# A change to a kernel

A Trainium2 kernel in raw Bass. Each change is traced through the code before it is run; then its result is given, and at the end why.

## The inputs

The reference program's inputs, by name, type and shape:

~~~text
L0_attn_x: float32 [32, 256, 128]
L0_attn_W_qkv: float32 [384, 128]
L0_attn_W_out: float32 [128, 128]
L0_ffn_wqkv: float32 [2, 128, 1536]
L0_ffn_q_scale: float32 [2, 64]
L0_ffn_k_scale: float32 [2, 64]
L0_ffn_wo: float32 [2, 512, 128]
L0_ffn_ln_g: float32 [2, 128]
L0_ffn_ln_b: float32 [2, 128]
L0_ffn_w1: float32 [2, 128, 682]
L0_ffn_b1: float32 [2, 682]
L0_ffn_w2: float32 [2, 341, 128]
L0_ffn_b2: float32 [2, 128]
~~~

## The kernel

This version passes the check below. Parts that the changes do not touch are left out, as marked.

~~~python
import numpy as np
from contextlib import ExitStack
import concourse.bass as bass
from concourse import mybir
F32 = mybir.dt.float32
F32R = mybir.dt.float32r
BF16 = mybir.dt.bfloat16
ALU = mybir.AluOpType
ACT = mybir.ActivationFunctionType
AX = mybir.AxisListType
SEQS, T, D = 32, 256, 128
TILES = T // 128
EPS = 1e-5
MASKED = -1e30
HA, DA = 16, 8
CHUNKS = HA // 4
SCALE_A = float(np.float32(1.0) / np.sqrt(np.float32(DA)))
HB, DB, WINDOW = 8, 64, 64
# ... lines 19 to 23 left out
def live(seq):
    return not isinstance(seq, int) or 0 <= seq < SEQS
def count(seq, per_seq, unit=0):
    return seq * per_seq + unit + 1
def landed(seq, parity):
    return seq * 8 + (16 - 8 * parity)
def masked_max(nc, neg_max, scores, mask):
    return nc.vector.tensor_tensor_reduce(out=scores, in0=scores, in1=mask, scale=-1.0, scalar=-MASKED, op0=ALU.add,
                                          op1=ALU.min, accum_out=neg_max)
def build(nc, t, out):
    with ExitStack() as ctx:
        def sb(name, shape, dt=F32):
            return ctx.enter_context(nc.sbuf_tensor(name, shape, dt))
        quad = ctx.enter_context(nc.psum_tensor("quad", [128, 4, 512], F32))
        banks = [quad[:, i, :] for i in range(4)]
        banks += [ctx.enter_context(nc.psum_tensor(f"bank{i}", [128, 512], F32)) for i in range(4, 8)]
        m = dict(
            xa=sb("xa", [128, SEQS * TILES, D]),
            z=sb("z", [128, SEQS * TILES, D]),
            ident=sb("ident", [128, 128]),
# ... lines 44 to 50 stand in the diff
        constants(nc, ctx, t, window, mlp)
        with nc.Fori(0, DEPTH) as layer:
            window_stage(nc, t, m, quad, banks, window, layer)
            mlp_stage(nc, t, m, banks, mlp, layer, out)
def constants(nc, ctx, t, window, mlp):
    loaded = ctx.enter_context(nc.semaphore("const_loaded"))
    names = ("rope", "head_sum", "mask_q", "mask_k", "head_row")
    with nc.Block() as block:
        @block.sync
        def _(sp):
            for name in names:
                sp.dma_start(window[name][:], t["b_" + name]).then_inc(loaded, 16)
            sp.wait_ge(loaded, 16 * len(names))
        @block.vector
        def _(dve):
            nc.vector.memset(window["hT"][64:128, 0:1], 0.0)
            dve.wait_ge(loaded, 16 * len(names))
# ... lines 68 to 74 stand in the diff
            return ctx.enter_context(nc.sbuf_tensor("a_" + name, shape, dt))
        def sem(name):
            return ctx.enter_context(nc.semaphore("a_" + name))
        w_qk = sb("w_qk", [128, 4, 128])
        w_v = sb("w_v", [128, 128])
# ... lines 80 to 86 stand in the diff
        sel = sb("sel", [128, 2, 2, CHUNKS, 128], F32R)
        ones = sb("ones", [128, 32])
# ... lines 89 to 100 left out
        qk = sb("qk", [128, 2, T])
        qk_hi = sb("qk_hi", [128, 2, T], F32R)
# ... lines 103 to 109 stand in the diff
        neg_maxT = [sb(f"neg_maxT{i}", [3 * HA, T], BF16) for i in range(2)]
        probs = sb("probs", [128, 8, 384])
# ... lines 112 to 117 stand in the diff
        x_in = [sem("x_in0"), sem("x_in1")]
        const_set = sem("const_set")
# ... lines 120 to 130 left out
        z_set = sem("z_set")
        xT_mm = sem("xT_mm")
        xT_set = sem("xT_set")
        qk_mm = sem("qk_mm")
        swap_mm = sem("swap_mm")
        v_mm = sem("v_mm")
# ... lines 137 to 144 left out
        s_mm = sem("s_mm")
        max_set = sem("max_set")
        m_step = sem("m_step")
        mT_mm = sem("mT_mm")
        mT_set = sem("mT_set")
        p_mm = sem("p_mm")
        mx_mm = sem("mx_mm")
        mx_set = sem("mx_set")
        p_exp = sem("p_exp")
# ... lines 154 to 164 left out
        LAG = 6
        def e_head(p, k):
            return (p - 1, k - LAG) if k >= LAG else (p - 2, 16 - LAG + k)
# ... lines 168 to 180 left out
        def _(sp):
            for name, dst in (("ident", ident[:]), ("identb", identb[:])):
                sp.dma_start(dst, t[name]).then_inc(const_in, 16)
            for name, dst in (("w_qk", w_qk[:]), ("w_v", w_v[:]), ("w_out", w_out[:]), ("rope_c", rope_c[:]),
                              ("rope_s", rope_s[:]), ("mask_q", mask_q[:]), ("max_rows", max_rows[:]), ("k_ones", k_ones[:]),
                              ("sel", sel_raw[:])):
                sp.dma_start(dst, t["a_" + name]).then_inc(const_in, 16)
            for s in range(2):
                sp.dma_start(xa[:, rows(s), :], x_tiles[s]).then_inc(x_in[s], 16)
            with sp.Fori(1, SEQS // 2) as i:
                for par in range(2):
                    s = i * 2 + par
                    sp.wait_ge(x_in[par], landed(s - 2, par))
                    sp.dma_start(xa[:, rows(s), :], x_tiles[bass.ds(s, 1)].rearrange("n p t d -> p (n t) d")).then_inc(x_in[par], 16)
        @block.gpsimd
        def _(pool):
            nc.gpsimd.memset(v[0][:], 0.0).then_inc(const_set, 1)
            nc.gpsimd.memset(v[1][:], 0.0).then_inc(const_set, 1)
# ... lines 199 to 205 stand in the diff
                                        base=0, channel_multiplier=-1).then_inc(p_set, 1)
            def norm_apply(s, dst, mv, rs, centred, dst_sem):
                wide = [128, TILES, D]
                pool.sem_inc(pool_held, 1)
                nc.gpsimd.tensor_tensor(dst, xa[:, rows(s), :], mv[:, :, 0:1].broadcast_to(wide), ALU.subtract).then_inc(centred, 1)
                pool.wait_ge(centred, count(s, 1))
                pool.sem_inc(pool_held, 1)
                nc.gpsimd.tensor_tensor(dst, dst, rs[:].unsqueeze(2).broadcast_to(wide), ALU.mult).then_inc(dst_sem, 1)
# ... lines 214 to 247 left out
        def _(pe):
# ... lines 249 to 251 left out
            def transpose_x(s):
# ... lines 253 to 257 left out
                for i in range(TILES):
                    last = nc.tensor.transpose(bank_7[:, i * 128:(i + 1) * 128], xn[:, i, :], ident[:])
                last.then_inc(xT_mm, 1)
            def project_qk(s, par):
# ... lines 262 to 264 left out
                for i in range(2):
                    last = nc.tensor.matmul(bank_6[:, i * T:(i + 1) * T], w_qk[:, i, :], xT[par][:], start=True, stop=True)
                last.then_inc(qk_mm, 1)
            def project_swapped(s, par):
                for i in range(2):
                    last = nc.tensor.matmul(bank_7[:, i * T:(i + 1) * T], w_qk[:, 2 + i, :], xT[par][:], start=True, stop=True)
                last.then_inc(swap_mm, 1)
            def project_v(s, par):
# ... lines 273 to 276 left out
                for i in range(TILES):
                    last = nc.tensor.matmul(bank_7[:, i * 128:(i + 1) * 128], xT[par][:, i * 128:(i + 1) * 128], w_v[:],
                                            start=True, stop=True)
                last.then_inc(v_mm, 1)
            def spread(s, c):
# ... lines 282 to 290 left out
                for i in range(2):
                    dst = bank_6[:, i * T:(i + 1) * T]
# ... lines 293 to 318 stand in the diff
                else:
                    pe.wait_ge(mx_set, count(s, 2, 0))
                for i in range(2):
                    last = nc.tensor.matmul(bank_m[:, i * T:(i + 1) * T], max_rows[:, 2 * pair + i, :], neg_maxT[par][:],
                                            start=True, stop=True)
                last.then_inc(mx_mm, 1)
            def weigh(s, c, par):
# ... lines 326 to 330 left out
                for half in range(2):
                    for kt in range(2):
                        for j in range(4):
# ... lines 334 to 337 left out
                            last = nc.tensor.matmul(dst, lhs, src, start=(kt == 0), stop=(kt == 1), skip_group_check=True)
                last.then_inc(o_mm, 1)
            def transpose_max(s):
# ... lines 341 to 346 left out
                for i in range(2):
                    last = nc.tensor.transpose(partsT[0:3 * HA, i * 128:(i + 1) * 128], parts[:, i, :], identb[:])
                last.then_inc(mT_mm, 1)
            def project_out(s, i):
# ... lines 351 to 353 left out
                elif live(s + 1):
                    pe.wait_ge(mx_set, count(s + 1, 2, 1))
                elif live(s - 1):
                    pe.wait_ge(xa_set, count(s - 1, 1))
                for c in range(CHUNKS):
                    last = nc.tensor.matmul(bank_m[:, i * 128:(i + 1) * 128], oT[:, c, i * 128:(i + 1) * 128],
                                            w_out[:, c, :], start=(c == 0), stop=(c == CHUNKS - 1))
# ... lines 361 to 371 stand in the diff
                        spread(p + 1, 0)
                    if k == 12 and live(p - 1):
# ... lines 374 to 393 left out
        def _(dve):
            dve.wait_ge(const_in, 16 * N_CONST)
            nc.vector.tensor_copy(sel[:].rearrange("p a b c n -> p (a b c n)"), sel_raw[:]).then_inc(sel_set, 1)
            def norm_stats(s, st, mv, st_sem, mv_sem, done):
# ... lines 398 to 404 left out
                for i in range(TILES):
                    dve.wait_ge(st_sem, count(s, 2, i))
# ... lines 407 to 424 stand in the diff
                nc.vector.tensor_tensor(rest2[:], rest1[:], parts[:, :, HA:2 * HA], ALU.subtract).then_inc(m_step, 1)
                dve.wait_ge(m_step, count(s, 5, 3))
                nc.vector.tensor_copy(parts[:, :, 2 * HA:3 * HA], rest2[:]).then_inc(m_step, 1)
            def set_max(s, par):
# ... lines 429 to 431 left out
                nc.vector.tensor_copy(neg_maxT[par][:], partsT[0:3 * HA, :]).then_inc(mT_set, 1)
            def add_max(s, pair, par):
                dve.wait_ge(mx_mm, count(s, 2, pair))
                q = slots[par][:, 2 * pair:2 * pair + 2, 0, :]
                nc.vector.tensor_tensor(q, q.bitcast(F32), bank_m[:].rearrange("p (a t) -> p a t", a=2), ALU.add).then_inc(mx_set, 1)
            def normalize(s, c):
# ... lines 438 to 440 left out
                nc.vector.tensor_tensor(oT[:, c, :], bank_o[:, 0:T], inv_den[:], ALU.mult).then_inc(oT_set, 1)
            def period(p, par):
                for k in range(16):
                    if k == 3 and live(p - 1):
# ... lines 445 to 451 stand in the diff
                    if k == 6 and live(p + 1):
                        dve.wait_ge(qk_mm, count(p + 1, 1))
                        if live(p):
                            dve.wait_ge(qk_set, count(p, 1))
                        nc.vector.tensor_tensor(rot_c[:], bank_6[:].rearrange("p (a t) -> p a t", a=2), rope_c[:],
                                                ALU.mult).then_inc(rot_c_set, 1)
                    if k == 7 and live(p + 1):
                        dve.wait_ge(swap_mm, count(p + 1, 1))
                        nc.vector.tensor_tensor(rot_s[:], bank_7[:].rearrange("p (a t) -> p a t", a=2), rope_s[:],
                                                ALU.mult).then_inc(rot_s_set, 1)
# ... lines 462 to 477 left out
        def _(act):
            nc.scalar.preload_act_table_set("natural_log_exp_and_others")
            act.wait_ge(const_set, 4)
            def rsqrt_var(s, mv, lv, rs, mv_sem, lv_sem, rs_sem, used):
# ... lines 482 to 485 left out
                act.wait_ge(lv_sem, count(s, 1))
                if live(s - 1):
# ... lines 488 to 497 stand in the diff
                    act.wait_ge(invd_set, count(s, 4, c - 1))
                nc.scalar.activation(log_den[:], bank_o[:, T:2 * T], ACT.Ln).then_inc(logd_set, 1)
                act.wait_ge(logd_set, count(s, 4, c))
                if c > 0 or live(s - 1):
                    act.wait_ge(oT_set, count(s, 4, c - 1))
                nc.scalar.activation(inv_den[:], log_den[:], ACT.Exp, scale=-1.0).then_inc(invd_set, 1)
# ... lines 504 to 517 stand in the diff
                    if k == 13 and live(p + 1):
                        set_slots(p + 1, 0, 1 - par)
                    if k == 14 and live(p):
                        act.wait_ge(v_mm, count(p, 1))
# ... lines 522 to 545 left out
def window_stage(nc, t, m, quad, banks, w, layer):
    z, ident, identb = m["z"], m["ident"], m["identb"]
# ... lines 548 to 550 left out
    s_ = w["sems"]
    def count(seq, per_seq, unit=0):
        return (layer * SEQS + seq) * per_seq + unit + 1
# ... lines 554 to 561 left out
    def rows(seq):
        return bass.ds(seq * TILES, TILES) if not isinstance(seq, int) else slice(seq * TILES, seq * TILES + TILES)
    UNITS = ("q heads 0-3", "k heads 0-3", "q heads 4-7", "k heads 4-7")
    with nc.Block() as block:
        @block.sync
        def _(sp):
            for name in ("w_qk", "w_v", "w_o", "scales"):
                sp.dma_start(g[name] if name in ("w_qk", "w_v") else g[name][:], t["b_" + name][bass.ds(layer, 1)].rearrange("l p n -> p (l n)")).then_inc(s_["w_in"], 16)
            def period(p, par):
                s = p + 1
                if live(s):
                    sp.wait_ge(s_["rnorm"], count(s, 1))
                    if live(s - 1):
# ... lines 575 to 581 stand in the diff
            def add_halves(s, u):
                pool.wait_ge(s_["rot"], count(s, 8, 2 * u + 1))
                if live(s - 1):
                    pool.wait_ge(s_["normed"], count(s - 1, 4, u))
                for half in range(2):
                    nc.gpsimd.tensor_tensor(g["unit"][u][:, half, :], g["rot_c"][u % 2][:, half, :],
                                            g["rot_s"][u % 2][:, 1 - half, :], ALU.add).then_inc(s_["summed"], 1)
            def period(p, par):
                if live(p + 2):
                    if live(p + 1):
                        pool.wait_ge(s_["hT_mm"], count(p + 1, 1))
                    pool.sem_inc(s_["pool_held"], 1)
                    nc.gpsimd.tensor_copy(g["z_in"][:], z[:, rows(p + 2), :]).then_inc(s_["z_in"], 1)
# ... lines 595 to 597 left out
                if live(p + 2):
                    pool.wait_ge(s_["hT_hi"], count(p + 2, 1))
                    if live(p):
                        pool.wait_ge(s_["v_mm"], count(p, 2, 1))
                    nc.gpsimd.tensor_tensor(g["hT_lo"][par][:], g["hT"][:], g["hT_hi"][par][:].bitcast(F32),
                                            ALU.subtract).then_inc(s_["hT_lo"], 1)
# ... lines 604 to 607 left out
        def _(pe):
            pe.wait_ge(s_["w_in"], 64 * (layer + 1))
# ... lines 610 to 621 stand in the diff
            def project_qk(s, u, par):
                if u == 0:
                    pe.wait_ge(s_["hT_lo"], count(s, 1))
                if u > 0 or live(s - 1):
                    pe.wait_ge(s_["rot"], count(s, 8, 2 * u - 1))
                for half in range(2):
                    dst, c = bank_6[:, half * T:(half + 1) * T], slice((2 * u + half) * 128, (2 * u + half + 1) * 128)
                    nc.tensor.matmul(dst, g["w_qk_hi"][:, c], g["hT_hi"][par][:], start=True, stop=False)
                    nc.tensor.matmul(dst, g["w_qk_hi"][:, c], g["hT_lo"][par][:], start=False, stop=False)
                    last = nc.tensor.matmul(dst, g["w_qk_lo"][:, c], g["hT_hi"][par][:], start=False, stop=True)
                last.then_inc(s_["qk_mm"], 1)
            def project_v(s, i, par):
                if i == 0 and live(s - 2):
                    pe.wait_ge(s_["logd"], count(s - 2, 2, 1))
                elif i == 1 or live(s - 1):
                    pe.wait_ge(s_["v"], count(s, 2, i - 1))
                hi, lo = (g[part][par][:, i * 128:(i + 1) * 128] for part in ("hT_hi", "hT_lo"))
                nc.tensor.matmul(bank_7[:], hi, g["w_v_hi"][:], start=True, stop=False)
                nc.tensor.matmul(bank_7[:], hi, g["w_v_lo"][:], start=False, stop=False)
# ... lines 641 to 650 stand in the diff
                                                start=(half == 0), stop=(half == 1), skip_group_check=True)
                last.then_inc(s_["ssq_mm"], 1)
# ... lines 653 to 655 left out
            def score(s, group, par):
                pe.wait_ge(s_["normed"], count(s, 4, 2 * group + 1))
                if live(s - 2 + group):
                    pe.wait_ge(s_["p"], count(s - 2 + group, 2, 1 - group))
                elif group == 1 or live(s - 1):
                    pe.wait_ge(s_["max"], count(s - 1 + group, 4, 3 - 2 * group))
                for half in range(2):
                    q, k = strips(s, group, par, 0, half), strips(s, group, par, 1, half)
                    for j in range(4):
                        nc.tensor.matmul(quad[:, j, 0:128], q[j][:, 0:128], k[j][:, 0:128], start=(half == 0), stop=False,
                                         skip_group_check=True)
                    for j in range(4):
                        nc.tensor.matmul(quad[:, j, 128:320], q[j][:, 128:256], k[j][:, 64:256], start=False, stop=False,
                                         skip_group_check=True)
                for j in range(4):
                    last = nc.tensor.matmul(quad[:, j, 0:320], identb[:], g["mask_q"][:], start=False, stop=True,
                                            skip_group_check=True)
                last.then_inc(s_["s_mm"], 1)
            def score_t(s, group, par):
                if group == 0:
                    pe.wait_ge(s_["mT"], count(s, 1))
                if live(s + 1):
                    pe.wait_ge(s_["max"], count(s + 1, 4, 2 * group + 1))
                else:
                    pe.wait_ge(s_["p"], count(s - 1 + group, 2, 1 - group))
                for half in range(2):
                    q, k = strips(s, group, par, 0, half), strips(s, group, par, 1, half)
                    for j in range(4):
                        nc.tensor.matmul(quad[:, j, 0:192], k[j][:, 0:128], q[j][:, 0:192], start=(half == 0), stop=False,
                                         skip_group_check=True)
                    for j in range(4):
                        nc.tensor.matmul(quad[:, j, 192:320], k[j][:, 128:256], q[j][:, 128:256], start=False, stop=False,
                                         skip_group_check=True)
                r = [slice(32 * j, 32 * j + 6) for j in range(4)]
                nm = g["neg_maxT"][par]
                for j in range(4):
                    nc.tensor.matmul(quad[:, j, 0:192], g["head_row"][r[j], group, :], nm[r[j], 0:192], start=False, stop=False,
                                     skip_group_check=True)
                for j in range(4):
                    nc.tensor.matmul(quad[:, j, 192:320], g["head_row"][r[j], group, :], nm[r[j], 128:256], start=False, stop=False,
                                     skip_group_check=True)
                for j in range(4):
                    last = nc.tensor.matmul(quad[:, j, 0:320], identb[:], g["mask_k"][:], start=False, stop=True,
                                            skip_group_check=True)
                last.then_inc(s_["p_mm"], 1)
            def weigh(s, group, par):
# ... lines 702 to 705 left out
                def head_tiles(dst, lhs, first):
                    for kt in range(2):
                        for j in range(4):
                            src = g["probs"][:, 4 * group + j, 192:320] if kt else g["probs"][:, 4 * group + j, 0:192]
                            last = nc.tensor.matmul(dst[32 * j:32 * j + 32, (128 if kt else 0):(256 if kt else 192)], lhs(kt, j), src,
                                                    start=(kt == 0 and first), stop=(kt == 1), skip_group_check=True)
                    return last
# ... lines 713 to 719 left out
                head_tiles(bank_o[:, T:2 * T], v_of(1), False).then_inc(s_["o_mm"], 1)
            def transpose_max(s):
# ... lines 722 to 729 stand in the diff
                last.then_inc(s_["mT_mm"], 1)
            def project_out(s, i, par):
# ... lines 732 to 737 stand in the diff
                    pe.wait_ge(s_["mT"], count(s + 1, 1))
                elif live(s - 1):
                    pe.wait_ge(s_["z_set"], count(s - 1, 1))
                for c in range(4):
                    last = nc.tensor.matmul(bank_m[:, i * 128:(i + 1) * 128], g["oT"][par][:, c, i * 128:(i + 1) * 128],
                                            g["w_o"][:, c * D:(c + 1) * D], start=(c == 0), stop=(c == 3))
                last.then_inc(s_["out_mm"], 1)
            def period(p, par):
                if live(p):
                    score(p, 0, par)
# ... lines 748 to 753 left out
                if live(p - 1):
                    score_t(p - 1, 0, 1 - par)
                if live(p):
                    project_v(p, 0, par)
                if live(p + 1):
# ... lines 759 to 770 stand in the diff
                    project_qk(p + 2, 0, par)
                if live(p - 1):
                    score_t(p - 1, 1, 1 - par)
# ... lines 774 to 780 left out
        def _(dve):
            dve.wait_ge(s_["w_in"], 64 * (layer + 1))
# ... lines 783 to 794 left out
            def row_max(s, group, par):
                dve.wait_ge(s_["s_mm"], count(s, 2, group))
                for i, cols in enumerate((slice(0, 128), slice(128, 320))):
                    nc.vector.tensor_reduce(g["row_max"][par][:, i, 4 * group:4 * group + 4], quad[:, :, cols], AX.X, ALU.max
                                            ).then_inc(s_["max"], 1)
            def cut_max(s, par):
                mx = g["row_max"][par][:].rearrange("p i (a j) -> p i j a", j=4)
                parts = g["parts"][:].rearrange("p i (j n) -> p i j n", j=4)
# ... lines 803 to 818 left out
            def set_max(s, par):
                dve.wait_ge(s_["mT_mm"], count(s, 1))
                if live(s - 2):
                    dve.wait_ge(s_["p_mm"], count(s - 2, 2, 1))
                nc.vector.tensor_copy(g["neg_maxT"][par][:], partsT).then_inc(s_["mT"], 1)
            def rotate(s, u):
                dve.wait_ge(s_["squares"], count(s, 4, u))
                if u >= 2 or live(s - 1):
                    dve.wait_ge(s_["summed"], 2 * count(s, 4, u - 2))
                src = bank_6[:].rearrange("p (a t) -> p a t", a=2)
                nc.vector.tensor_tensor(g["rot_c"][u % 2][:], src, g["tab_c"][:, u % 2], ALU.mult).then_inc(s_["rot"], 1)
                nc.vector.tensor_tensor(g["rot_s"][u % 2][:], src, g["tab_s"][:, u % 2], ALU.mult).then_inc(s_["rot"], 1)
            def clip_squares(s):
                dve.wait_ge(s_["ssq_mm"], count(s, 1))
                if live(s - 1):
                    dve.wait_ge(s_["log_norm"], count(s - 1, 1))
                nc.vector.tensor_scalar(g["ssq"][:], bank_m[:, 0:T], NORM_MIN ** 2, None, ALU.max).then_inc(s_["ssq"], 1)
            def apply_norms(s, pair, par):
                dve.wait_ge(s_["rep_in"], 64 * count(s, 1))
                dve.wait_ge(s_["summed"], 2 * count(s, 4, 2 * pair + 1))
                if live(s - 2):
                    dve.wait_ge(s_["p_mm"], count(s - 2, 2, pair))
                for side in range(2):
                    u = 2 * pair + side
                    nc.vector.tensor_tensor(g["heads"][par][u][:], g["unit"][u][:],
                                            g["rep"][u][:].unsqueeze(1).broadcast_to([128, 2, T]),
                                            ALU.mult).then_inc(s_["normed"], 1)
            def set_oT(s, group, par):
# ... lines 847 to 850 left out
                nc.vector.tensor_tensor(g["oT"][par][:, 2 * group:2 * group + 2, :], bank_o[:].rearrange("p (h t) -> p h t", h=2),
                                        g["inv_den"][:].unsqueeze(1).broadcast_to([128, 2, T]), ALU.mult).then_inc(s_["oT"], 1)
# ... lines 853 to 863 left out
            def period(p, par):
                if live(p + 1):
                    rotate(p + 1, 1)
                if live(p):
                    row_max(p, 0, par)
# ... lines 869 to 875 left out
                    rotate(p + 1, 2)
                if live(p - 3):
# ... lines 878 to 887 stand in the diff
                    set_oT(p - 1, 0, 1 - par)
                if live(p + 2):
# ... lines 890 to 897 left out
        def _(act):
# ... lines 899 to 907 left out
            def invert_den(s, group):
# ... lines 909 to 915 left out
                nc.scalar.activation(g["inv_den"][:], g["log_den"][:], ACT.Exp, scale=-1.0).then_inc(s_["invd"], 1)
            def square(s, u):
                act.wait_ge(s_["qk_mm"], count(s, 4, u))
                if live(s - 1):
                    act.wait_ge(s_["ssq_mm"], count(s - 1, 1))
                elif u == 0:
                    act.wait_ge(s_["w_lo"], 2 * (layer + 1))
                nc.scalar.activation(g["sq"][u], bank_6[:].rearrange("p (a t) -> p a t", a=2), ACT.Square).then_inc(s_["squares"], 1)
            def invert_norms(s):
                act.wait_ge(s_["ssq"], count(s, 1))
                if live(s - 1):
                    act.wait_ge(s_["rnorm"], count(s - 1, 1))
                nc.scalar.activation(g["log_ssq"][:], g["ssq"][:], ACT.Ln, scale=NORM_SHIFT ** 2).then_inc(s_["log_norm"], 1)
                act.wait_ge(s_["log_norm"], count(s, 1))
                if live(s - 1):
                    act.wait_ge(s_["rep_in"], 64 * count(s - 1, 1))
                nc.scalar.activation(g["rn"][:], g["log_ssq"][:], ACT.Exp, scale=-0.5).then_inc(s_["rnorm"], 1)
            def set_hT(s):
                act.wait_ge(s_["hT_mm"], count(s, 1))
                if live(s - 1):
                    act.wait_ge(s_["hT_lo"], count(s - 1, 1))
                nc.scalar.activation(g["hT"][0:64, :], bank_m[0:64, 0:T], ACT.Copy).then_inc(s_["hT_psum"], 1)
                nc.scalar.activation(g["hT"][64:128, 1:T], bank_m[64:128, 0:T - 1], ACT.Copy).then_inc(s_["hT_psum"], 1)
            def high_hT(s, par):
                act.wait_ge(s_["hT_psum"], count(s, 2, 1))
                if live(s - 2):
                    act.wait_ge(s_["v_mm"], count(s - 2, 2, 1))
                nc.scalar.activation(g["hT_hi"][par][:], g["hT"][:], ACT.Copy).then_inc(s_["hT_hi"], 1)
            def set_v(s, i, par):
                act.wait_ge(s_["v_mm"], count(s, 2, i))
# ... lines 946 to 948 left out
            def period(p, par):
# ... lines 950 to 961 left out
                if live(p):
                    set_v(p, 1, par)
# ... lines 964 to 973 stand in the diff
                    exp_group(p - 1, 1)
            periods(act, period)
def window_buffers(nc, ctx):
    def sb(name, shape, dt=F32):
        return ctx.enter_context(nc.sbuf_tensor("b_" + name, shape, dt))
    g = {name: sb(name, shape) for name, shape in dict(
# ... lines 980 to 982 left out
        z_in=[128, TILES, D], ssq=[128, T], log_ssq=[128, T], rn=[128, T],
        probs=[128, HB, 320], log_den=[128, T], inv_den=[128, T], hT=[128, T],
# ... lines 985 to 995 left out
    for part in ("hT_hi", "hT_lo"):
        g[part] = [sb(f"{part}{i}", [128, T], F32R) for i in range(2)]
    g["mask_q"] = sb("mask_q", [128, 320], BF16)
    g["mask_k"] = sb("mask_k", [128, 320], BF16)
    g["head_row"] = sb("head_row", [128, 2, 128], BF16)
    g["parts"] = sb("parts", [128, 2, 128], BF16)
    g["neg_maxT"] = [sb(f"neg_maxT{i}", [128, T], BF16) for i in range(2)]
    names = """w_in normed p_mm rot summed hT_mm z_in z_set ssq hT_psum hT_hi hT_lo rep_in w_hi w_lo v v_mm qk_mm squares ssq_mm mT rnorm
        max s_mm p oT den_mm o_mm cut mT_mm out_mm tables log_norm logd invd half_stats pe_held dve_held pool_held""".split()
    g["sems"] = {name: ctx.enter_context(nc.semaphore("b_" + name)) for name in names}
    return g
def mlp_stage(nc, t, m, banks, w, layer, out):
    z, xa, ident = m["z"], m["xa"], m["ident"]
    g = w
    s_ = w["sems"]
    N = SEQS * TILES
    stats, mv, rb, rb_next = m["half_stats"], g["mv"], g["rb"], g["rb_next"]
    def count(seq, per_seq, unit=0):
        return (layer * SEQS + seq) * per_seq + unit + 1
    def rows(seq):
        return bass.ds(seq * TILES, TILES) if not isinstance(seq, int) else slice(seq * TILES, seq * TILES + TILES)
    def by_tile(a):
        return a.rearrange("p (s i) -> p i s", i=TILES)
    with nc.Block() as block:
# ... lines 1020 to 1038 left out
        def _(dve):
# ... lines 1040 to 1047 left out
            means, squares = (stats[:, :, :, i:6:3].rearrange("p h n e -> p n h e") for i in (1, 2))
# ... lines 1049 to 1088 left out
    with nc.Block() as block:
# ... lines 1090 to 1094 left out
                    nc.gpsimd.tensor_tensor(g["hT_lo"][1 - par][:], g["hT"][1 - par][:], g["hT_hi"][1 - par][:].bitcast(F32),
                                            ALU.subtract).then_inc(s_["hT_lo"], 1)
# ... lines 1097 to 1122 left out
        def _(pe):
            def period(p, par):
# ... lines 1125 to 1143 left out
                if live(p - 1):
# ... lines 1145 to 1147 left out
                    for i in range(TILES):
                        for c in range(3):
                            last = nc.tensor.matmul(bank_o[:, i * D:(i + 1) * D], g["hid"][1 - par][:, c, i * 128:(i + 1) * 128],
# ... lines 1151 to 1210 left out
def mlp_buffers(nc, ctx, window):
    def sb(name, shape, dt=F32):
        return ctx.enter_context(nc.sbuf_tensor("c_" + name, shape, dt))
# ... lines 1214 to 1225 left out
    g["sems"] = {name: ctx.enter_context(nc.semaphore("c_" + name)) for name in names}
    g["sems"]["stored"] = [g["sems"]["stored0"], g["sems"]["stored1"]]
    return g
def layouts(x):
    bf = np.dtype("bfloat16")
# ... lines 1231 to 1246 left out
    for h in range(HA):
        wo[32 * (h % 4):32 * (h % 4) + DA, h // 4, :] = woT[DA * h:DA * h + DA, :]
    c["a_w_out"] = wo
    freqs = (1.0 / np.float32(10000.0) ** (np.arange(0, DA, 2, dtype=f) / DA)).astype(f)
    ang = np.outer(np.arange(T, dtype=f), freqs).astype(f)
    cos, sin = np.cos(ang).astype(f), np.sin(ang).astype(f)
    pair = (np.arange(128) % DA) // 2
    rc = cos.T[pair]
    rs = sin.T[pair] * np.where(np.arange(128) % 2 == 0, -1, 1).astype(f)[:, None]
# ... lines 1256 to 1262 stand in the diff
            for slot, part in enumerate(order):
                for d in range(DA):
# ... lines 1265 to 1268 left out
    cols = [side * inner + (4 * g + j) * DB + half * 32 + d
            for g in range(2) for side in range(2) for half in range(2) for j in range(4) for d in range(32)]
    c["b_w_qk"] = wqkv[:, :, cols]
# ... lines 1272 to 1327 left out
~~~

## The check

Each version is built for the chip and then run in the instruction-level simulator with its race detector on. The run must end, and the outputs must be finite and agree with the reference within bounds. A version can fail by a data race, a semaphore race, a deadlock, NaN or inf, wrong values, a read of memory that it has not written, or a refusal by the build. The simulator fills memory that was never written with NaN and refuses most reads of bytes that still belong to an earlier tile.

## Change 1, to the kernel above

~~~diff
--- before.py
+++ after.py
@@ -44,7 +44,7 @@
             identb=sb("identb", [128, 128], BF16),
             eps=sb("eps", [128, 1]),
         )
-        attention_stage(nc, t, m, banks)
+        attention_stage(nc, t, m, quad, banks)
         m["half_stats"] = sb("half_stats", [128, 2, SEQS * TILES, 6])
         window = window_buffers(nc, ctx)
         mlp = mlp_buffers(nc, ctx, window)
@@ -68,7 +68,7 @@
             nc.vector.memset(mlp["zeros"][:], 0.0)
             nc.vector.memset(window["ones"][:], 1.0)
             nc.vector.memset(window["parts"][:], 0.0)
-def attention_stage(nc, t, m, banks):
+def attention_stage(nc, t, m, quad, banks):
     xa, z, ident, identb, eps = (m[k] for k in ("xa", "z", "ident", "identb", "eps"))
     with ExitStack() as ctx:
         def sb(name, shape, dt=F32):
@@ -80,7 +80,7 @@
         w_out = sb("w_out", [128, CHUNKS, 128])
         rope_c = sb("rope_c", [128, 2, T])
         rope_s = sb("rope_s", [128, 2, T])
-        mask_q = sb("mask_q", [128, 3 * 128])
+        mask_q = sb("mask_q", [128, 2, 128], BF16)
         max_rows = sb("max_rows", [3 * HA, CHUNKS, 128], BF16)
         k_ones = sb("k_ones", [128, 1])
         sel_raw = sb("sel_raw", [128, 16 * 128])
@@ -103,7 +103,7 @@
         qk_lo = sb("qk_lo", [128, 2, T], F32R)
         slots = [sb(f"slots{i}", [128, CHUNKS, 2, T], F32R) for i in range(2)]
         v = [sb(f"v{i}", [128, TILES, HA, 32]) for i in range(2)]
-        neg_max = [sb(f"neg_max{i}", [128, 2, HA]) for i in range(2)]
+        row_maxs = [sb(f"row_max{i}", [128, 2, HA]) for i in range(2)]
         rest1 = sb("rest1", [128, 2, HA])
         rest2 = sb("rest2", [128, 2, HA])
         parts = sb("parts", [128, 2, 3 * HA], BF16)
@@ -112,6 +112,7 @@
         log_den = sb("log_den", [128, T])
         inv_den = sb("inv_den", [128, T])
         oT = sb("oT", [128, CHUNKS, T])
+        pair_s, pair_p = quad[:, 0:2, 0:384], quad[:, 2:4, 0:384]
         bank_s, bank_p, bank_o, bank_m, bank_6, bank_7 = banks[0:2], banks[2:4], banks[4], banks[5], banks[6], banks[7]
         partsT = bank_m[:, 0:T // 2].bitcast(BF16)
         const_in = sem("const_in")
@@ -199,7 +200,7 @@
             nc.gpsimd.memset(ones[:], 1.0).then_inc(const_set, 1)
             nc.gpsimd.memset(eps[:], EPS).then_inc(const_set, 1)
             def mask(s, h):
-                pool.wait_ge(p_exp, count(s, 16, h))
+                pool.wait_ge(p_exp, count(s, 8, h // 2))
                 pool.sem_inc(pool_held, 1)
                 diag = probs[:, h % 8, :].rearrange("p (a n) -> p a n", n=128)[:, 0:3:2, :]
                 nc.gpsimd.affine_select(out=diag, in_=diag, pattern=[[0, 2], [1, 128]], compare_op=ALU.is_ge, fill=0.0,
@@ -293,26 +294,59 @@
                     nc.tensor.matmul(dst, sel[:, i, 0, c, :], qk_hi[:, i, :], start=True, stop=False)
                     last = nc.tensor.matmul(dst, sel[:, i, 1, c, :], qk_lo[:, i, :], start=False, stop=True)
                 last.then_inc(sel_mm, 1)
-            def score(s, h, par):
+            def score_wait(s, h):
                 if h % 4 == 0:
                     pe.wait_ge(slots_set, 2 * count(s, 4, h // 4))
                 if h >= 2 or live(s - 1):
-                    pe.wait_ge(max_set, 2 * count(s, 16, h - 2))
-                r = slice(32 * (h % 4), 32 * (h % 4) + 32)
-                q, k, bank = slots[par][r, h // 4, 0, :], slots[par][r, h // 4, 1, :], bank_s[h % 2]
-                nc.tensor.matmul(bank[:, 0:128], q[:, 0:128], k[:, 0:128], start=True, stop=False, skip_group_check=True)
-                nc.tensor.matmul(bank[:, 128:384], q[:, 128:256], k[:, 0:256], start=False, stop=True,
-                                 skip_group_check=True).then_inc(s_mm, 1)
-            def score_t(s, h, par):
+                    pe.wait_ge(max_set, 2 * count(s, 8, h // 2 - 1))
+            def score_t_wait(s, h):
                 if h % 8 == 0:
                     pe.wait_ge(mx_set, count(s, 2, h // 8))
                 if h >= 2 or live(s - 1):
-                    pe.wait_ge(p_exp, count(s, 16, h - 2))
+                    pe.wait_ge(p_exp, count(s, 8, h // 2 - 1))
+            def head_qk(h, par):
                 r = slice(32 * (h % 4), 32 * (h % 4) + 32)
-                q, k, bank = slots[par][r, h // 4, 0, :], slots[par][r, h // 4, 1, :], bank_p[h % 2]
-                nc.tensor.matmul(bank[:, 0:256], k[:, 0:128], q[:, 0:256], start=True, stop=False, skip_group_check=True)
-                nc.tensor.matmul(bank[:, 256:384], k[:, 128:256], q[:, 128:256], start=False, stop=True,
-                                 skip_group_check=True).then_inc(p_mm, 1)
+                return slots[par][r, h // 4, 0, :], slots[par][r, h // 4, 1, :]
+            def score_first(h, par):
+                for i in range(2):
+                    q, k = head_qk(h + i, par)
+                    nc.tensor.matmul(bank_s[i][:, 0:128], q[:, 0:128], k[:, 0:128], start=True, stop=False, skip_group_check=True)
+            def score_second(h, par):
+                for i in range(2):
+                    q, k = head_qk(h + i, par)
+                    last = nc.tensor.matmul(bank_s[i][:, 128:384], q[:, 128:256], k[:, 0:256], start=False, stop=False,
+                                            skip_group_check=True)
+                return last
+            def score_t_first(h, par):
+                for i in range(2):
+                    q, k = head_qk(h + i, par)
+                    nc.tensor.matmul(bank_p[i][:, 0:256], k[:, 0:128], q[:, 0:256], start=True, stop=False, skip_group_check=True)
+            def score_t_second(h, par):
+                for i in range(2):
+                    q, k = head_qk(h + i, par)
+                    last = nc.tensor.matmul(bank_p[i][:, 256:384], k[:, 128:256], q[:, 128:256], start=False, stop=True,
+                                            skip_group_check=True)
+                last.then_inc(p_mm, 1)
+            def scores(p, k, par):
+                s, h = e_head(p, k)
+                par_t = 1 - par if k >= LAG else par
+                if live(p):
+                    score_wait(p, k)
+                    score_first(k, par)
+                if live(s):
+                    score_t_wait(s, h)
+                    score_t_first(h, par_t)
+                if live(p):
+                    score_second(k, par)
+                if live(s):
+                    score_t_second(h, par_t)
+                if live(p):
+                    mask_scores()
+            def mask_scores():
+                for i in range(2):
+                    diag = bank_s[i][:, 0:384].rearrange("p (a n) -> p a n", n=128)[:, 0:3:2, :]
+                    last = nc.tensor.matmul(diag, identb[:], mask_q[:], start=False, stop=True, skip_group_check=True)
+                last.then_inc(s_mm, 1)
             def place_max(s, pair, par):
                 if pair == 0:
                     pe.wait_ge(mT_set, count(s, 1))
@@ -361,11 +395,8 @@
                 last.then_inc(out_mm, 1)
             def period(p, par):
                 for k in range(16):
-                    if live(p):
-                        score(p, k, par)
-                    s, h = e_head(p, k)
-                    if live(s):
-                        score_t(s, h, 1 - par if k >= LAG else par)
+                    if k % 2 == 0:
+                        scores(p, k, par)
                     if k in (0, 3, 8) and live(p):
                         spread(p, 1 + (k + 1) // 4)
                     if k == 13 and live(p + 1):
@@ -407,18 +438,19 @@
                     dve.sem_inc(dve_held, 1)
                     nc.vector.bn_aggr(mv[:, i, :], st[:, i, :]).then_inc(mv_sem, 1)
             def row_max(s, h, par):
-                dve.wait_ge(s_mm, count(s, 16, h))
+                dve.wait_ge(s_mm, count(s, 8, h // 2))
                 dve.sem_inc(dve_held, 1)
                 for i, cols in enumerate((slice(0, 128), slice(128, 384))):
-                    masked_max(nc, neg_max[par][:, i, h:h + 1], bank_s[h % 2][:, cols], mask_q[:, cols]).then_inc(max_set, 1)
+                    nc.vector.tensor_reduce(row_maxs[par][:, i, h:h + 2], pair_s[:, :, cols], AX.X, ALU.max).then_inc(max_set, 1)
             def cut_max(s, par):
-                nm = neg_max[par]
-                dve.wait_ge(max_set, 2 * count(s, 16, 15))
+                mx = row_maxs[par]
+                dve.wait_ge(max_set, 2 * count(s, 8, 7))
                 if live(s - 1):
                     dve.wait_ge(mT_mm, count(s - 1, 1))
-                nc.vector.tensor_copy(parts[:, :, 0:HA], nm[:]).then_inc(m_step, 1)
+                nc.vector.tensor_scalar(parts[:, :, 0:HA], mx[:], -1.0, None, ALU.mult).then_inc(m_step, 1)
                 dve.wait_ge(m_step, count(s, 5, 0))
-                nc.vector.tensor_tensor(rest1[:], nm[:], parts[:, :, 0:HA], ALU.subtract).then_inc(m_step, 1)
+                nc.vector.scalar_tensor_tensor(out=rest1[:], in0=mx[:], scalar=-1.0, in1=parts[:, :, 0:HA], op0=ALU.mult,
+                                               op1=ALU.subtract).then_inc(m_step, 1)
                 dve.wait_ge(m_step, count(s, 5, 1))
                 nc.vector.tensor_copy(parts[:, :, HA:2 * HA], rest1[:]).then_inc(m_step, 1)
                 dve.wait_ge(m_step, count(s, 5, 2))
@@ -445,7 +477,7 @@
                         set_max(p - 1, 1 - par)
                     if k in (5, 8) and live(p - 1):
                         add_max(p - 1, k // 8, 1 - par)
-                    if live(p):
+                    if k % 2 == 0 and live(p):
                         row_max(p, k, par)
                     if k == 0 and live(p - 1):
                         cut_max(p - 1, 1 - par)
@@ -488,10 +520,10 @@
                     act.wait_ge(used, count(s - 1, 1))
                 nc.scalar.activation(rs[:], lv[:], ACT.Exp, scale=-0.5).then_inc(rs_sem, 1)
             def exp_head(s, h):
-                act.wait_ge(p_mm, count(s, 16, h))
+                act.wait_ge(p_mm, count(s, 8, h // 2))
                 if h % 4 == 0 and (h >= 8 or live(s - 1)):
                     act.wait_ge(o_mm, count(s, 4, h // 4 - 2))
-                nc.scalar.activation(probs[:, h % 8, :], bank_p[h % 2][:, 0:384], ACT.Exp, scale=SCALE_A).then_inc(p_exp, 1)
+                nc.scalar.activation(probs[:, h % 8:h % 8 + 2, :], pair_p, ACT.Exp, scale=SCALE_A).then_inc(p_exp, 1)
             def invert_den(s, c):
                 act.wait_ge(o_mm, count(s, 4, c))
                 if c > 0 or live(s - 1):
@@ -504,14 +536,14 @@
             def set_slots(s, c, par):
                 act.wait_ge(sel_mm, count(s, 4, c))
                 if live(s - 2):
-                    act.wait_ge(p_mm, count(s - 2, 16, 4 * c + 3))
+                    act.wait_ge(p_mm, count(s - 2, 8, 2 * c + 1))
                 nc.scalar.activation(slots[par][:, c, 0, :], bank_6[:, 0:T], ACT.Copy).then_inc(slots_set, 1)
                 nc.scalar.activation(slots[par][:, c, 1, :], bank_6[:, T:2 * T], ACT.Identity, bias=k_ones[:, 0:1]
                                      ).then_inc(slots_set, 1)
             def period(p, par):
                 for k in range(16):
                     s, h = e_head(p, k)
-                    if live(s):
+                    if k % 2 == 0 and live(s):
                         exp_head(s, h)
                     if k in (0, 3, 8) and live(p):
                         set_slots(p, 1 + (k + 1) // 4, par)
@@ -575,7 +607,8 @@
                         sp.wait_ge(s_["normed"], count(s - 1, 4, 3))
                     for u in range(4):
                         norms = g["rn"][32 * u:32 * u + 4, :]
-                        sp.dma_start(g["rep"][u][:], norms.unsqueeze(1).broadcast_to([4, 32, T])).then_inc(s_["rep_in"], 16)
+                        sp.dma_start(g["rep"][u][:].rearrange("(j r) t -> r j t", j=4),
+                                     norms.unsqueeze(0).broadcast_to([32, 4, T])).then_inc(s_["rep_in"], 16)
             periods(sp, period)
         @block.gpsimd
         def _(pool):
@@ -610,12 +643,8 @@
             pe.wait_ge(s_["w_lo"], 2 * (layer + 1))
             def transpose_z(s):
                 pe.wait_ge(s_["z_in"], count(s, 1))
-                if live(s - 3):
-                    pe.wait_ge(s_["mT"], count(s - 3, 1))
-                elif live(s - 2):
-                    pe.wait_ge(s_["ssq"], count(s - 2, 1))
-                elif live(s - 1):
-                    pe.wait_ge(s_["hT_psum"], count(s - 1, 2, 1))
+                if live(s - 1):
+                    pe.wait_ge(s_["ssq"], count(s - 1, 1))
                 for i in range(TILES):
                     last = nc.tensor.transpose(bank_m[:, i * 128:(i + 1) * 128], g["z_in"][:, i, :], ident[:])
                 last.then_inc(s_["hT_mm"], 1)
@@ -641,10 +670,10 @@
                 nc.tensor.matmul(bank_7[:], lo, g["w_v_hi"][:], start=False, stop=True).then_inc(s_["v_mm"], 1)
             def sum_squares(s):
                 pe.wait_ge(s_["squares"], count(s, 4, 3))
-                if live(s + 1):
-                    pe.wait_ge(s_["hT_psum"], count(s + 1, 2, 1))
+                if live(s - 2):
+                    pe.wait_ge(s_["mT"], count(s - 2, 1))
                 else:
-                    pe.wait_ge(s_["mT"], count(s - 2, 1))
+                    pe.wait_ge(s_["hT_psum"], count(s, 2, 1))
                 for half in range(2):
                     for u in range(4):
                         last = nc.tensor.matmul(bank_m[32 * u:32 * u + 32, 0:T], g["head_sum"][:], g["sq"][u][:, half, :],
@@ -722,8 +751,8 @@
                 pe.wait_ge(s_["cut"], count(s, 5, 4))
                 if live(s - 2):
                     pe.wait_ge(s_["z_set"], count(s - 2, 1))
-                elif live(s + 1):
-                    pe.wait_ge(s_["ssq"], count(s + 1, 1))
+                elif live(s + 2):
+                    pe.wait_ge(s_["hT_psum"], count(s + 2, 2, 1))
                 pe.sem_inc(s_["pe_held"], 1)
                 for i in range(2):
                     last = nc.tensor.transpose(partsT[:, i * 128:(i + 1) * 128], g["parts"][:, i, :], identb[:])
@@ -732,6 +761,8 @@
                 pe.wait_ge(s_["oT"], count(s, 2, 1))
                 if i == 1:
                     pass
+                elif live(s + 4):
+                    pe.wait_ge(s_["hT_psum"], count(s + 4, 2, 1))
                 elif live(s + 3):
                     pe.wait_ge(s_["ssq"], count(s + 3, 1))
                 elif live(s + 1):
@@ -759,12 +790,12 @@
                     project_qk(p + 1, 3, 1 - par)
                 if live(p):
                     project_v(p, 1, par)
+                if live(p + 1):
+                    sum_squares(p + 1)
                 if live(p + 2):
                     transpose_z(p + 2)
                 if live(p):
                     score(p, 1, par)
-                if live(p + 1):
-                    sum_squares(p + 1)
                 if live(p - 1):
                     weigh(p - 1, 0, 1 - par)
                 if live(p + 2):
@@ -878,10 +909,10 @@
                     half_stats(p - 3)
                 if live(p + 1):
                     rotate(p + 1, 3)
+                if live(p + 1):
+                    clip_squares(p + 1)
                 if live(p):
                     row_max(p, 1, par)
-                if live(p + 1):
-                    clip_squares(p + 1)
                 if live(p):
                     cut_max(p, par)
                 if live(p - 1):
@@ -964,10 +995,10 @@
                 if live(p + 2):
                     set_hT(p + 2)
                     high_hT(p + 2, par)
+                if live(p + 1):
+                    invert_norms(p + 1)
                 if live(p - 1):
                     invert_den(p - 1, 0)
-                if live(p + 1):
-                    invert_norms(p + 1)
                 if live(p + 2):
                     square(p + 2, 0)
                 if live(p - 1):
@@ -1256,7 +1287,7 @@
     c["a_rope_c"] = np.stack([rc, rc], 1)
     c["a_rope_s"] = np.stack([rs, rs], 1)
     tri = np.where(np.arange(128)[None, :] > np.arange(128)[:, None], MASKED, 0.0)
-    c["a_mask_q"] = np.concatenate([tri, 0 * tri, tri], 1).astype(f)
+    c["a_mask_q"] = np.stack([tri, tri], 1).astype(bf)
     sel = np.zeros((128, 2, 2, CHUNKS, 128), f)
     for side, order in enumerate(((0, 0, 1), (0, 1, 0))):
         for h in range(HA):
~~~

### Trace

1. The diff, in order.
 - `build`/`attention_stage`: `quad` is passed in. `mask_q` becomes BF16 [128,2,128], `neg_max` becomes `row_maxs`, and the views `pair_s` (banks 0-1) and `pair_p` (banks 2-3) are added.
 - Pool `mask`: `p_exp` is counted 8 per sequence.
 - PE: `score`/`score_t` become paired pieces plus `mask_scores`; `s_mm` and `p_mm` drop to 8 per sequence; `period` calls `scores` on even k.
 - DVE: `row_max` is a two-head `tensor_reduce`; `cut_max` negates.
 - ACT: `exp_head` writes two heads; the `p_mm` wait in `set_slots` is rescaled.
 - Window SP: the `rep` DMA is reshaped.
 - Window PE: the `bank_m` waits change in `transpose_z`, `sum_squares`, `transpose_max` and `project_out`, and `sum_squares` moves before `transpose_z`.
 - Window DVE: `clip_squares` precedes `row_max(p, 1)`. ACT: `invert_norms` precedes `invert_den(p-1, 0)`.
 - `layouts`: `a_mask_q` is stacked as bf.

2. The mask arithmetic. `score_first` writes columns 0:128 with `start=True`, which clears the bank's bits. `score_second` writes 128:384 with their bits clear, so it overwrites. `diag` is blocks 0 and 2, columns 0:128 and 256:384: query tile 0 on key tile 0, and query tile 1 on key tile 1. Block 1 is fully visible. `identb` times `mask_q` adds `tri` with `start=False`, where bits are set. Both sides are [128,2,128], in one bank, BF16 on both operands. -1e30 fits bf16 and the sums stay finite.

3. Row tiles. Heads 0 and 1 use row tiles 0 and 1 and banks 0 and 1; each bank gets one row tile from its head. Could the 128-row mask matmul meet a strip's write still in flight? It occupies every row group, and the Trainium skill (TensorE page) says matmuls start and complete in program order. The window's `score` follows its strips with the same full-height form. The next pair (tiles 2 and 3) waits on `max_set`, which follows `s_mm`. Closed.

4. Counts on `s_mm` and `max_set`. One `s_mm` per pair gives 8. `row_max(s, h)` waits `count(s, 8, h // 2)`: s=0, h=0 waits 1; h=14 waits 8; s=31, h=14 waits 256. `max_set` rises by 2 per pair. `score_wait` waits `2 * count(s, 8, h // 2 - 1)`: h=2 waits 2, h=0 with s=1 waits 16. `cut_max` waits `2 * count(s, 8, 7)`, all 16. The reduce reads [128,2,cols] and writes [128,2]; it touches banks 0-1 only after `s_mm`.

5. Counts on `p_mm` and `p_exp`. LAG is 6, so even k gives even h: k=6 gives (p-1,0), k=0 gives (p-2,10). `score_t_wait` at h=0 waits `count(s, 8, -1)`, every exp of s-1. `exp_head` writes `probs` h%8 and h%8+1; its `o_mm` wait at h%4==0 covers the four slots of that chunk, both pairs. Pool waits pair h//2 before masking h. `set_slots` waits `2 * c + 1`, the pair holding head 4c+3. Does the last `score_t` read of the slots precede it? Yes, for chunk 2 at k=3 the wait is for heads 10-11 of p-2, issued at k=0.

6. Deadlock in the interleave. At k=6 PE waits `max_set` of pair 2 (DVE k=4), then `mx_set` pair 0, which DVE issues at k=5, before its k=6 `row_max`. At k=14 h=8 needs `mx_set` pair 1 from DVE k=8. At k=4 `score_wait` needs slots chunk 1, set by ACT at k=0. At k=0 of the next period h=10 needs exp of pair 8-9, which needs `o_mm` chunk 0, the same wait head 8 already carried. The place of `weigh` is left out, but the old h=10 had the same dependence. No cycle is visible.

7. `cut_max`. parts = bf16(-mx), rest1 = mx·(-1) - parts, as before in value. `row_maxs` alternates by `par`; period p writes one and cuts the other. The `m_step` waits separate dependent DVE steps. Both SBUF inputs start in quadrant 0. The `mask_q` tile shrinks from 1536 to 512 bytes per partition. Its load is still in `const_in`; PE's waiting lines 249-251 are left out. The DRAM declaration is left out too; `bf` is defined in `layouts`.

8. `bank_m` in the window. PE order from period p on is now `sum_squares(p+1)`, `transpose_z(p+2)`, then, by the waits, `project_out(p-2)` and, in period p+1, `transpose_max(p)`.
 - `sum_squares(s)` waits `mT(s-2)`, the reader of `transpose_max(s-2)`. At s=0 (p=-1) and s=1 (p=0) it waits `hT_psum(s)`, whose transpose was the last writer.
 - `transpose_z(s)` waits `ssq(s-1)`, reader of the sums.
 - `project_out(s)` waits `hT_psum(s+4)`, then `ssq(s+3)` when p+2 is dead, then `mT(s+1)`. Each is the preceding user.
 - `transpose_max(s)` waits `z_set(s-2)`, or `hT_psum(s+2)` for s=0,1.
 Every writer follows its predecessor's reader.

9. Does the tighter chain close a cycle? `transpose_z(p+2)` needs DVE `clip_squares(p+1)`, now before `row_max(p, 1)`, whose score PE issues later. Left in the old place it would have locked; the move prevents that. `clip_squares` needs `ssq_mm(p+1)`, needing `squares` unit 3. ACT reaches `invert_norms(p+1)` with only `set_hT` and `high_hT` ahead of it after `set_v`, so square 3 must lie before `set_hT`. `rotate(p+1, 3)` needs `summed` of unit 1 from Pool. Would Pool do that after `hT_lo(p+2)`? Lines 595-597 and 604-607, where the calls stand, are left out; nothing printed places it there.

10. ACT order. `invert_norms(p+1)` needs `ssq(p+1)`, already required by `hT_mm(p+2)`. Its `rep_in` wait is on s-1. `invert_den(p-1, 0)` needs `weigh`, later on PE. No loop.

11. The `rep` DMA. Old: `rep[32j+r] = norms[j]` with source [4,32,T]. New: destination `"(j r) t -> r j t"`, source `norms.unsqueeze(0).broadcast_to([32, 4, T])`, so element (r,j,t) goes to partition 32j+r from norm row j. The mapping is identical under flat indexing, each destination is named once, and `rep_in` still rises 16 per DMA. Is it legal? The Trainium skill (DMA page) warns that an SBUF-side pattern whose non-leading dim steps partitions builds and runs, yet on the chip takes the partition from dim 0 only. Here j steps 32 partitions on the destination, and one on the source. On silicon this is a real fault. The check runs in the simulator, and nothing printed shows it using the chip's reading. By that page neuron-cc refuses only the plain transposed form. The suspicion stays open: under the chip's reading, partitions 32-127 of `rep` would be unwritten.

12. Weighing. Counts, bank hand-overs and engine orders close on the printed lines. The riskiest access on schedule is `transpose_z` into `bank_m`, closed by `pe.wait_ge(s_["ssq"], count(s - 1, 1))`. The remaining risk is the `rep` DMA of step 11, right under flat addressing and wrong under the chip's. The forecast is a pass in this check, with that DMA as the main doubt.

Verdict before the run: it passes the check (chance of passing: 66 in 100).

### Result

The version was refused by the build.

~~~text
AssertionError: Cannot rearrange SBTensorHandle or PSumTensorHandle across different partitions
  line 598, in window_stage: @block.sync
  line 612, in _: periods(sp, period)
  line 588, in periods: period(p, p % 2)
  line 610, in period: sp.dma_start(g["rep"][u][:].rearrange("(j r) t -> r j t", j=4),
~~~

## Trying a fix

Step 11 of the trace named the `rep` DMA, whose destination steps partitions in a later dim. The build says the same of line 610: `rearrange("(j r) t -> r j t", j=4)` splits the partition dim of `g["rep"][u]`. The destination has to stay whole, partition first, with the repeat on the source, as before the change.

~~~diff
--- before.py
+++ after.py
@@ -608,6 +608,5 @@
                     for u in range(4):
                         norms = g["rn"][32 * u:32 * u + 4, :]
-                        sp.dma_start(g["rep"][u][:].rearrange("(j r) t -> r j t", j=4),
-                                     norms.unsqueeze(0).broadcast_to([32, 4, T])).then_inc(s_["rep_in"], 16)
+                        sp.dma_start(g["rep"][u][:], norms.unsqueeze(1).broadcast_to([4, 32, T])).then_inc(s_["rep_in"], 16)
             periods(sp, period)
         @block.gpsimd
~~~

The restored DMA is the form that passed before, writes partition 32j+r from norm row j, and still adds 16 to `rep_in`, so no count moves. The build stopped in the window stage, so the rest of that stage and all simulation are unseen. The doubts left are the new `bank_m` order, with left-out Pool lines, and the paired scores. The trace's counts close on both, which favours a pass. Chance of passing: 77 in 100.

The patched version passed the check.

The run confirms that the old `rep` DMA form builds and that the rest of the change passes with it; the patched version was not run on a chip. The patch cures the fault but gives up the reshaped DMA, a part of the change. The try's "has to stay whole" is too strong: slices of the 128 rows that keep the partition axis first leave that axis unsplit too.

## Why change 1 failed

The rule that decides the case comes from the message: in raw Bass this builder refuses a `rearrange` that splits the partition axis of an SBUF or PSUM tensor (an `SBTensorHandle` or `PSumTensorHandle`). The Trainium skill's SBUF and DMA pages state a chip rule that fits it: partitions come from dim 0 alone. Before the change, the destination was plain `g["rep"][u][:]`, and the repeat stood on the source. Whether the builder would refuse the new source by itself was not run.

On a chip. The build refuses this version, so no program exists and nothing reaches a chip.

The trace in hindsight. Step 11 found the place and the rule, but left its suspicion open on the wrong question. It took the page's "builds and runs" as leave from this builder and left only a simulator question open. It did not ask how the builder treats a `rearrange` that splits the partition axis. The message and the DMA page differ here: the page says such a pattern builds, while this builder rejects the rearrange on an SBUF tensor. The printed code pointed to the danger: the printed on-chip rearranges before the change, such as `"p (a t) -> p a t"` and `"p i (a j) -> p i j a"`, all keep `p` whole and first.

Step 12 ranked a pass above a fault that step 11 had itself called real on silicon. Step 11's ending, with partitions 32-127 of `rep` unwritten, was a guess that no run shows. The patched version passed with the paired scores and the new `bank_m` order in place, which agrees with the conclusions of steps 4, 5 and 8. Step 9 had left the place of the Pool calls open, and no deadlock showed there.

To carry over. When a change reshapes an SBUF or PSUM operand, of a DMA or of any other instruction, check that the partition axis stays unsplit and in dim 0; in raw Bass a `rearrange` such as `"(j r) t -> r j t"` on such a tensor is refused by this builder, even when the flat element mapping is right.
